# A change to a kernel

A Trainium2 kernel in raw Bass. Each change is traced through the code before it is run; then its result is given, and at the end why.

## The inputs

The reference program's inputs, by name, type and shape:

~~~text
L0_attn_x: float32 [4, 2048, 256]
L0_attn_W_in: float32 [256, 264]
L0_attn_b_in: float32 [264]
L0_attn_W_g: float32 [264, 8]
L0_attn_b_g: float32 [8]
L0_attn_W_out: float32 [264, 256]
L0_attn_b_out: float32 [256]
L0_ffn_wg: float32 [32, 256]
L0_ffn_w1: float32 [32, 256, 256]
L0_ffn_w2: float32 [32, 256, 256]
L0_ffn_w3: float32 [32, 256, 256]
L0_ffn_sw1: float32 [256, 256]
L0_ffn_sw2: float32 [256, 256]
L0_ffn_sw3: float32 [256, 256]
~~~

## The kernel

This version passes the check below. Parts that the changes do not touch are left out, as marked.

~~~python
import concourse.bass as bass
from concourse import mybir
from contextlib import ExitStack
F32 = mybir.dt.float32
F32R = mybir.dt.float32r
BF16 = mybir.dt.bfloat16
I32 = mybir.dt.int32
U32 = mybir.dt.uint32
ALU = mybir.AluOpType
ACT = mybir.ActivationFunctionType
X = mybir.AxisListType.X
P = 128
D = 256
KD = D // P
B, S = 4, 2048
N = B * S
TILES = N // P
GT = 4
GN = GT * P
GROUPS = N // GN
SD = 8
E = 32
EG = 8
KEEP_GROUPS = 4
# ... lines 25 to 31 stand in the diff
WCOL = D + 1
FAR = 65536.0
LSC = D + E
SLOTS = 4
A_PAIRS = N // PAIR
# ... lines 37 to 44 left out
def build(nc, x, w_in, b_in, w_g, b_g, w_out, b_out, wg, w1, w2, w3, sw1, sw2, sw3, out):
    ctx = ExitStack()
    with ctx:
        def sb(name, shape, dt=F32):
            return ctx.enter_context(nc.sbuf_tensor(name, shape, dt))
        def bank(name):
            return ctx.enter_context(nc.psum_tensor(name, [P, 512], F32))
        def sem(name):
            return ctx.enter_context(nc.semaphore(name))
        slot_rows = nc.dram_tensor("slot_rows", (E * STRIDE, ROW), F32).ap()
        y_dram = nc.dram_tensor("y_sum", (N, D), F32).ap()
# ... lines 56 to 59 left out
        w_hl = [sb(f"w_hl{n}", [P, 6, KD, D], F32R) for n in range(2)]
        raw = sb("raw", [P, 3, KD * D])
        rows = [sb(f"rows{n}", [P, GT, ROW]) for n in range(SLOTS)]
        xh = sb("xh", [P, KD, GN], F32R)
        xl = sb("xl", [P, KD, GN], F32R)
        act = sb("act", [P, KD * PAIR])
        acth = sb("acth", [P, KD * PAIR], F32R)
        actl = sb("actl", [P, KD * PAIR], F32R)
        yw = sb("yw", [P, 2, D])
# ... lines 69 to 75 left out
        before = sb("before", [P, P], BF16)
# ... lines 77 to 89 left out
        logits = sb("logits", [P, GT, E])
# ... lines 91 to 99 left out
        e_marked = sb("e_marked", [P, GT, E + 4])
        meta = sb("meta", [P, 4, 2, 1 + E])
        chosen = sb("chosen", [P, GT, E], BF16)
        sel_sum = sb("sel_sum", [P, GT])
        dest_top = sb("dest_top", [P, GT, 8])
# ... lines 105 to 122 stand in the diff
            at[0] += n
            return scratch[0:parts, at[0] - n:at[0]]
        s_win = carve(P, KD * (D + SD)).rearrange("p (k c) -> p k c", k=KD)
        s_wout = carve(P, KD * D).rearrange("p (k c) -> p k c", k=KD)
        s_wout8 = carve(SD, D)
# ... lines 128 to 138 left out
        h1, h3, yb, gb = bank("h1"), bank("h3"), bank("yb"), bank("gb")
# ... lines 140 to 158 left out
        xt_ready = sem("xt_ready")
# ... lines 160 to 171 left out
        h3_ready = sem("h3_ready")
# ... lines 173 to 176 left out
        down_ready = sem("down_ready")
# ... lines 178 to 190 left out
        cnt_ready = sem("cnt_ready")
        count_step = sem("count_step")
        counts_ready = sem("counts_ready")
        zero_ready = sem("zero_ready")
        raw_loaded = sem("raw_loaded")
# ... lines 196 to 205 stand in the diff
        silu_y = sem("silu_y")
        gated = sem("gated")
        out_ready = sem("out_ready")
        out_stored = [sem(f"out_stored{n}") for n in range(SLOTS)]
        block = ctx.enter_context(nc.Block())
# ... lines 211 to 215 left out
        def y_buf(c):
            return rows[c % SLOTS][:, :, :].rearrange("p t c -> p (t c)")[:, 0:GT * D] \
                .rearrange("p (t c) -> p t c", t=GT)
        def is_zero(v):
            return isinstance(v, int) and v <= 0
        def group_loop(eng, body):
            turns = GROUPS // SLOTS - 1
            body(0, 0, 0)
            with eng.Fori(0, turns) as i:
                for n in range(1, SLOTS + 1):
                    body(i * SLOTS + n, i + n // SLOTS, n % SLOTS)
            for n in range(1, SLOTS):
                body(turns * SLOTS + n, turns, n)
# ... lines 229 to 234 left out
        def is_last(g):
            return isinstance(g, int) and g == GROUPS - 1
        def region(i):
            return slice(i * PAIR, i * PAIR + PAIR)
        def expert_loop(eng, section):
            section(0, 0, True)
            with eng.Fori(0, E // 2 - 1) as i:
# ... lines 242 to 253 stand in the diff
                if g >= SLOTS:
                    sp.wait_ge(x_loaded[g % SLOTS], 16 * (g // SLOTS))
                sp.dma_start(x_all[:, GT * g:GT * g + GT, :],
                             x_flat[GN * g:GN * g + GN, :].rearrange("(t p) c -> p t c", p=P)
                             ).then_inc(x_loaded[g % SLOTS], 16)
# ... lines 259 to 262 left out
            sp.dma_start(s_wr, wg).then_inc(setup_loaded, 16)
# ... lines 264 to 269 left out
            with sp.Fori(0, A_PAIRS) as q:
                sp.wait_ge(z_ready, 2 * q + 2)
                sp.dma_start(y_dram[bass.ds(q * PAIR, PAIR), :].rearrange("(t p) c -> p t c", p=P),
                             yw[:, :, :]).then_inc(z_stored, 16)
            def load_raw(e):
                for n, w in enumerate((w1, w3, w2)):
# ... lines 276 to 285 stand in the diff
            load_raw(0)
            sp.wait_ge(counts_ready, 1)
            sp.wait_ge(zero_ready, 1)
# ... lines 289 to 327 stand in the diff
            for c in range(GROUPS):
                if c >= SLOTS:
                    sp.wait_ge(out_stored[c % SLOTS], 16 * (c // SLOTS))
                sp.dma_start(y_buf(c), y_dram[GN * c:GN * c + GN, :].rearrange("(t p) c -> p t c", p=P)
                             ).then_inc(y_loaded[c % SLOTS], 16)
            for n in range(SLOTS):
                sp.wait_ge(out_stored[n], 16 * (GROUPS // SLOTS))
        @block.gpsimd
        def _(pool):
            pool.memset(ident[:, :], 0.0).then_inc(consts_ready, 1)
            pool.memset(before[:, :], 0.0).then_inc(consts_ready, 1)
            pool.memset(ones[:, :], 1.0).then_inc(consts_ready, 1)
            pool.iota(first_row_f[:, :], [[STRIDE, E]], 0, 0, allow_small_or_imprecise_dtypes=True).then_inc(consts_ready, 1)
            pool.iota(row_limit[:, :], [[STRIDE, E]], CAP, 0, allow_small_or_imprecise_dtypes=True).then_inc(consts_ready, 1)
# ... lines 342 to 346 left out
            pool.affine_select(out=before[:, :], in_=before[:, :], compare_op=ALU.is_ge, fill=1.0, base=0,
# ... lines 348 to 355 left out
            slot_bound = pool.to_reg(E * STRIDE - 1)
            token_bound = pool.to_reg(N - 1)
            def hold(sm, value):
                pool.wait_ge(sm, value)
                pool.sem_inc(held, 1)
            for n in range(SLOTS):
                pool.dma_start(primer[0:1, :], wg[n:n + 1, 0:1]).then_inc(scattered[n], 16)
                pool.wait_ge(scattered[n], 16)
            def scatter(g, turn, slot):
                hold(dispatch_ready, g + 1)
                for t in range(GT):
                    for k in range(K):
                        ins = pool.indirect_dma_start(
                            slot_rows, bass.IndirectOffsetOnAxis(dest_idx[slot][:, t, k:k + 1], 0),
                            rows[slot][:, t, :], None, bounds_check=slot_bound, oob_is_err=False)
# ... lines 371 to 400 stand in the diff
                pool.dma_start(out_flat[GN * c:GN * c + GN, :].rearrange("(t p) c -> p t c", p=P), y_buf(c)
                               ).then_inc(out_stored[c % SLOTS], 16)
        @block.tensor
        def _(pe):
# ... lines 405 to 414 left out
            for k in range(KD):
                last = nc.tensor.transpose(h1[:, k * E:k * E + E], s_wr[:, k * P:k * P + P], ident[0:E, 0:E])
            last.then_inc(setup_pe, 1)
# ... lines 418 to 423 left out
            for m in range(KD):
                for j in range(KD):
                    mm(yb[:, m * SD:m * SD + SD], s_wint[:, j, m * P:m * P + P], s_wg[:, j, :], start=(j == 0), stop=False)
                mm(yb[:, m * SD:m * SD + SD], s_wint8[:, m * P:m * P + P], s_wg8, start=False, stop=True)
# ... lines 428 to 436 left out
            pe.wait_ge(wh_ready, 3)
            pe.wait_ge(wl_ready, 3)
            def transposes(rows_t):
                for k in range(KD):
                    for t in range(2):
                        last = nc.tensor.transpose(xt[:, k * PAIR + t * P:k * PAIR + t * P + P],
                                                   rows_t[:, t, k * P:k * P + P], ident[:, :])
                last.then_inc(xt_ready, 1)
            def up(p, wts, cols, between=None):
                pe.wait_ge(xh_ready, p + 1)
                pe.wait_ge(xl_ready, p + 1)
                for n, (dst, taken, made) in enumerate(((h1, silu_ready, h1_ready), (h3, act_ready, h3_ready))):
                    if not is_zero(p):
                        pe.wait_ge(taken, p)
                    for m in range(KD):
                        for k in range(KD):
                            out = dst[:, m * PAIR:m * PAIR + PAIR]
                            high = wts[:, 2 * n, k, m * P:m * P + P]
                            low = wts[:, 2 * n + 1, k, m * P:m * P + P]
                            mm(out, high, xh[:, k, cols], start=(k == 0), stop=False)
                            mm(out, low, xh[:, k, cols], start=False, stop=False)
                            ins = mm(out, high, xl[:, k, cols], start=False, stop=(k == KD - 1))
                    ins.then_inc(made, 1)
                    if n == 0 and between is not None:
                        between()
            def down(p, wts, taken):
                for sm, v in taken:
                    if not is_zero(v):
                        pe.wait_ge(sm, v)
                for t in range(2):
                    pe.wait_ge(acth_ready, 2 * p + t + 1)
                    pe.wait_ge(actl_ready, 2 * p + t + 1)
                    for k in range(KD):
                        c = k * PAIR + t * P
                        dst = yb[:, t * D:t * D + D]
                        mm(dst, acth[:, c:c + P], wts[:, 4, k, :], start=(k == 0), stop=False)
                        mm(dst, acth[:, c:c + P], wts[:, 5, k, :], start=False, stop=False)
                        ins = mm(dst, actl[:, c:c + P], wts[:, 4, k, :], start=False, stop=(k == KD - 1))
                ins.then_inc(down_ready, 1)
            def positions(g):
                pe.wait_ge(chosen_ready, g + 1)
                pe.wait_ge(seen_ready, g + 1)
                if not is_zero(g):
                    pe.wait_ge(pos_taken, g)
                for t in range(GT):
                    mm(pos[:, t, :], before[:, :], chosen[:, t, :], start=True, stop=False)
# ... lines 483 to 487 left out
            def s_and_logits(p, i):
                for t in range(2):
                    dst = ls[t]
                    if not is_zero(p):
                        pe.wait_ge(ls_taken, 2 * p - 1 + t)
                    cols = slice(i * PAIR + t * P, i * PAIR + t * P + P)
# ... lines 494 to 499 left out
                for t in range(2):
                    cols = slice(i * PAIR + t * P, i * PAIR + t * P + P)
                    mm(ls[t][:, 0:D], state_hl[:, cols], wo[:, :], start=False, stop=True).then_inc(ls_ready, 1)
            def transpose_tokens(p, i, slot):
                pe.wait_ge(xn_ready, 2 * p + 2)
                if not is_zero(p):
                    pe.wait_ge(xh_ready, p)
                    pe.wait_ge(xl_ready, p)
                transposes(rows[slot][:, 2 * i:2 * i + 2, :])
            def gate_inputs(p, i):
                pe.wait_ge(xh_ready, p + 1)
                pe.wait_ge(xl_ready, p + 1)
                if not is_zero(p):
# ... lines 513 to 515 left out
                for k in range(KD):
                    mm(gb[0:40, 0:PAIR], wgh[:, k, :], xh[:, k, cols], start=(k == 0), stop=False)
                    mm(gb[0:40, 0:PAIR], wgl[:, k, :], xh[:, k, cols], start=False, stop=False)
                    ins = mm(gb[0:40, 0:PAIR], wgh[:, k, :], xl[:, k, cols], start=False, stop=(k == KD - 1))
# ... lines 520 to 523 left out
            def group(g, turn, slot):
                for i in range(2):
# ... lines 526 to 529 left out
                    if not is_zero(p):
                        down(p - 1, w_hl[1], [(z_ready, 2 * p - 2)])
                    if has_next:
                        gate_inputs(p + 1, 1 - i)
                    if i == 1 and not is_zero(g):
                        positions(g - 1)
                    up(p, w_hl[1], region(i))
                    if has_next:
                        s_and_logits(p + 1, 1 - i)
            group_loop(pe, group)
            down(A_PAIRS - 1, w_hl[1], [(z_ready, 2 * A_PAIRS - 2)])
# ... lines 541 to 570 stand in the diff
            n_setup = [0]
            def done(ins):
                n_setup[0] += 1
                ins.then_inc(setup_act, 1)
            sc.wait_ge(setup_pe, 1)
            done(av(s_wint, xt[:, :].rearrange("p (j c) -> p j c", j=KD), ACT.Copy))
            done(av(wch[:, :, D:LSC], h1[:, 0:KD * E].rearrange("p (k e) -> p k e", k=KD), ACT.Copy))
            sc.wait_ge(dve_consts, DVE_CONSTS)
            done(av(wgh[:, :, 32:40], s_win[:, :, D:D + SD], ACT.Copy))
            done(av(wo[0:SD, :], s_wout8, ACT.Copy))
            done(av(wo[32:32 + SD, :], s_wout8, ACT.Copy))
            sc.wait_ge(setup_pe, 2)
# ... lines 583 to 591 stand in the diff
            def norm_sd(chunk, cols=slice(None)):
                sc.wait_ge(var_ready, chunk + 1)
                av(sd[:, cols], sd[:, cols], ACT.Sqrt).then_inc(sd_ready, 1)
            def normalise(g, turn, slot, tiles):
                sc.wait_ge(norm_ready, norm_chunk(turn, slot))
                if not is_zero(turn):
                    sc.wait_ge(scattered[slot], turn * SCATTERS + 16)
                for t in tiles:
                    c = norm_column(slot) + t
                    av(rows[slot][:, t, 0:D], x_all[:, bass.ds(g * GT + t, 1), :].rearrange("p a c -> p (a c)"),
                       ACT.Identity, bias=shift[:, c:c + 1], scale=rstd[:, c:c + 1]).then_inc(xn_ready, 1)
            def exps(g):
                sc.wait_ge(centred, g + 1)
                av(ex[:, :, :], ex[:, :, :], ACT.Exp).then_inc(exp_ready, 1)
            def take_ls(p, i, g):
                for t in range(2):
                    n = 2 * p + t
                    sc.wait_ge(ls_ready, n + 1)
                    if i == 0 and t == 0 and not is_zero(g):
                        sc.wait_ge(centred, g)
                    av(s_all[:, bass.ds(n, 1), :].rearrange("p a c -> p (a c)"), ls[t][:, 0:D], ACT.Copy)
                    av(logits[:, 2 * i + t, :], ls[t][:, D:LSC], ACT.Copy).then_inc(ls_taken, 1)
            def xhigh(p, cols, wait=None):
                sc.wait_ge(xt_ready, p + 1)
                if wait is not None:
                    sc.wait_ge(*wait)
                av(xh[:, :, cols], xt[:, :].rearrange("p (k t) -> p k t", k=KD), ACT.Copy).then_inc(xh_ready, 1)
            def silu(p):
                sc.wait_ge(h1_ready, p + 1)
                if not is_zero(p):
                    sc.wait_ge(actl_ready, 2 * p)
                av(act[:, :], h1[:, :], ACT.Silu).then_inc(silu_ready, 1)
            def act_high(p):
                sc.wait_ge(act_ready, p + 1)
                if not is_zero(p):
                    sc.wait_ge(down_ready, p)
                for t in range(2):
                    av(tile_cols(acth, t), tile_cols(act, t), ACT.Copy).then_inc(acth_ready, 1)
            def take_z(p):
                sc.wait_ge(down_ready, p + 1)
                if not is_zero(p):
                    sc.wait_ge(z_stored, 16 * p)
                for t in range(2):
                    av(yw[:, t, :], yb[:, t * D:t * D + D], ACT.Copy).then_inc(z_ready, 1)
            def gates(p):
                sc.wait_ge(gb_ready, p + 1)
                if is_zero(p):
                    sc.wait_ge(wl_ready, 3)
                else:
                    sc.wait_ge(states_ready, p)
                av(gate, gb[0:SD, 0:PAIR], ACT.Tanh, bias=gate_bias[:, :], scale=0.5).then_inc(tanh_ready, 1)
                sc.wait_ge(tanh_ready, p + 1)
                av(omg, gate, ACT.Copy, bias=0.5, scale=-0.5).then_inc(omg_ready, 1)
                sc.wait_ge(omg_ready, p + 1)
                av(gate, gate, ACT.Copy, bias=0.5, scale=0.5).then_inc(gate_ready, 1)
            def states_high(p, i):
                sc.wait_ge(states_ready, p + 1)
                if not is_zero(p - 1):
                    sc.wait_ge(ls_ready, 2 * p - 2)
# ... lines 651 to 654 left out
            xhigh(0, region(0))
# ... lines 656 to 659 left out
            def group(g, turn, slot):
                for i in range(2):
                    p = g * 2 + i
                    has_next = i == 0 or not is_last(g)
                    if has_next:
                        xhigh(p + 1, region(1 - i), None if is_zero(p) else (h3_ready, p))
                    if i == 0 and not is_zero(g):
# ... lines 667 to 669 left out
                    if not is_zero(p):
                        take_z(p - 1)
                    silu(p)
# ... lines 673 to 676 left out
                    act_high(p)
                    if has_next:
                        take_ls(p + 1, 1 - i, g + i)
                    if i == 1 and slot == 0 and not is_zero(g):
                        norm_sd(turn + 1)
            group_loop(sc, group)
# ... lines 683 to 707 stand in the diff
                av(y_buf(c), y_buf(c), ACT.Silu).then_inc(silu_y, 1)
        @block.vector
        def _(ve):
            v = nc.vector
# ... lines 712 to 739 left out
            done(v.tensor_scalar(gate_bias[:, :], gb[0:SD, 0:1], s_bg, 0.5, ALU.add, ALU.mult))
            ve.wait_ge(setup_act, 8)
            done(v.tensor_tensor(wcl[:, :, 0:D], h3[:, :].rearrange("p (k c) -> p k c", k=KD),
                                 wch[:, :, 0:D].bitcast(F32), ALU.subtract))
            done(v.tensor_tensor(wgl[:, :, 0:SD], yb[:, 0:KD * SD].rearrange("p (k c) -> p k c", k=KD),
# ... lines 745 to 756 stand in the diff
            def statistics(g, turn, slot):
                ve.wait_ge(x_loaded[slot], turn * 16 + 16)
                if not is_zero(g):
                    ve.wait_ge(mean_ready, g * GT)
                for t in range(GT):
                    tile = g * GT + t
                    if not isinstance(g, int):
                        tile = nc.s_assert_within(tile, 0, TILES - 1, skip_runtime_bounds_check_because=
                                                  "the last turn skips the groups behind the last one")
                    v.bn_stats(stats[:, t, :], x_all[:, bass.ds(tile, 1), :].rearrange("p a c -> p (a c)")
# ... lines 767 to 770 left out
            def variances(groups, cols=slice(None)):
                ve.wait_ge(mean_ready, groups * GT)
                v.tensor_scalar(sd[:, cols], mean_var[:, cols, 1], EPS_LN, None, ALU.add).then_inc(var_ready, 1)
            def scale_and_shift(chunk, groups, cols=slice(None)):
# ... lines 775 to 780 left out
                v.tensor_scalar(half_var[:, cols], mean_var[:, cols, 1], -0.5, -0.5 * EPS_LN, ALU.mult, ALU.add)
                link(v.reciprocal(rstd0[:, cols], sd[:, cols]))
                link(v.tensor_tensor(newton[:, cols], rstd0[:, cols], rstd0[:, cols], ALU.mult))
                link(v.tensor_tensor(newton[:, cols], newton[:, cols], half_var[:, cols], ALU.mult))
                if not is_zero(groups):
                    ve.wait_ge(xn_ready, groups * GT)
                link(v.scalar_tensor_tensor(rstd[:, cols], newton[:, cols], 1.5, rstd0[:, cols], ALU.add, ALU.mult))
                v.scalar_tensor_tensor(shift[:, cols], mean_var[:, cols, 0], -1.0, rstd[:, cols], ALU.mult, ALU.mult
                                       ).then_inc(norm_ready, 1)
            def statistics_ahead(g, turn, slot):
                ahead = (g + LEAD, turn + (slot + LEAD) // SLOTS, (slot + LEAD) % SLOTS)
                if isinstance(g, int):
                    return
                if slot in (3, 0):
                    with ve.If(turn < GROUPS // SLOTS - (2 if slot else 1)):
# ... lines 796 to 801 left out
            def xlow(p, cols, wait=None):
                ve.wait_ge(xh_ready, p + 1)
                if wait is not None:
                    ve.wait_ge(*wait)
                v.tensor_tensor(xl[:, :, cols], xt[:, :].rearrange("p (k t) -> p k t", k=KD),
                                xh[:, :, cols].bitcast(F32), ALU.subtract).then_inc(xl_ready, 1)
            def gate_act(p):
                ve.wait_ge(h3_ready, p + 1)
                ve.wait_ge(silu_ready, p + 1)
                v.tensor_tensor(act[:, :], act[:, :], h3[:, :], ALU.mult).then_inc(act_ready, 1)
            def act_low(p):
                if not is_zero(p):
                    ve.wait_ge(down_ready, p)
                for t in range(2):
                    ve.wait_ge(acth_ready, 2 * p + t + 1)
                    v.tensor_tensor(tile_cols(actl, t), tile_cols(act, t), tile_cols(acth, t).bitcast(F32),
                                    ALU.subtract).then_inc(actl_ready, 1)
            def recurrence(p, i, starts):
                ve.wait_ge(gate_ready, p + 1)
                v.scalar_tensor_tensor(omg, gb[32:32 + SD, 0:PAIR], b_in_state[:, :], omg, ALU.add, ALU.mult
                                       ).then_inc(gated_in, 1)
                if not is_zero(p):
                    ve.wait_ge(states_ready, p)
                    if not is_zero(p - 1):
# ... lines 826 to 828 left out
                before = GN - 1 if i == 0 else PAIR - 1
                v.tensor_tensor_scan(states[:, region(i)], gate, omg, 0.0 if starts else states[:, before:before + 1],
                                     ALU.mult, ALU.add).then_inc(states_ready, 1)
# ... lines 832 to 845 left out
            def route_centre(g):
# ... lines 847 to 849 left out
                route_link(g, v.reduce_max(top[:, :], logits[:, :, :], X))
                v.tensor_tensor(ex[:, :, :], logits[:, :, :], over(top[:, :].unsqueeze(2), [P, GT, E]), ALU.subtract
                                ).then_inc(centred, 1)
            def route_groups(g, slot):
# ... lines 854 to 862 left out
                v.tensor_copy(rows[slot][:, :, TOK], token[:, bass.ds(g * GT, GT)])
# ... lines 864 to 870 left out
            def route_experts(g):
                mark_best(g, g_marked, g_max, g_top)
                route_link(g, v.tensor_scalar(g_keep[:, :, :], g_marked[:, :, 0:EG], MARK, -4.0, ALU.is_lt, ALU.mult))
                route_unlinked(g, v.tensor_tensor(masked[:, :, 0:E].rearrange("p t (g e) -> p t g e", g=EG),
                                                  ex[:, :, :].rearrange("p t (g e) -> p t g e", g=EG),
                                                  over(g_keep[:, :, :].unsqueeze(3), [P, GT, EG, E // EG]), ALU.add))
# ... lines 877 to 883 left out
            def route_weights(g, slot):
                ve.wait_ge(chosen_ready, g + 1)
                route_link(g, v.tensor_tensor(sel[:, :, :], ex[:, :, :], chosen[:, :, :], ALU.mult))
                route_link(g, v.reduce_sum(sel_sum[:, :], sel[:, :, :], X))
                route_link(g, v.scalar_tensor_tensor(sel_sum[:, :], total[:, :], EPS_W, sel_sum[:, :], ALU.mult, ALU.add))
                route_link(g, v.reciprocal(sel_sum[:, :], sel_sum[:, :]))
                v.tensor_tensor(rows[slot][:, :, WCOL:ROW], sel[:, :, :],
                                over(sel_sum[:, :].unsqueeze(2), [P, GT, E]), ALU.mult).then_inc(route_step, 1)
                step[0] += 1
            def route_place(g):
# ... lines 894 to 896 left out
                v.scalar_tensor_tensor(dest[:, :, :], dest[:, :, :], FAR, pos, ALU.mult, ALU.add).then_inc(pos_taken, 1)
# ... lines 898 to 900 left out
                route_unlinked(g, v.scalar_tensor_tensor(dest[:, :, :], dest[:, :, :], 1.0, chosen[:, :, :],
                                                         ALU.add, ALU.mult))
            def route_send(g, slot):
# ... lines 904 to 908 left out
                v.tensor_scalar(dest_idx[slot][:, :, :], dest_top[:, :, 0:K], -1.0, None, ALU.add
                                ).then_inc(dispatch_ready, 1)
                v.tensor_tensor(seen[:, :], seen[:, :], seen_new[:, :], ALU.add).then_inc(seen_ready, 1)
# ... lines 912 to 920 left out
            xlow(0, region(0))
            recurrence(0, 0, True)
            states_low(0, 0)
            def group(g, turn, slot):
                before_slot = (slot - 1) % SLOTS
                for i in range(2):
                    p = g * 2 + i
                    has_next = i == 0 or not is_last(g)
                    if has_next:
                        xlow(p + 1, region(1 - i), None if is_zero(p) else (h3_ready, p))
                    if i == 0:
                        if slot == 1:
                            scale_and_shift(turn + 1, g + 1)
                        if not is_zero(g):
                            route_groups(g - 1, before_slot)
                    elif not is_zero(g):
                        statistics_ahead(g, turn, slot)
                        route_weights(g - 1, before_slot)
                    if has_next:
                        recurrence(p + 1, 1 - i, i == 1 and slot == SLOTS - 1)
                    if not is_zero(g):
# ... lines 942 to 947 left out
                    gate_act(p)
                    if i == 1:
                        if not is_zero(g):
                            route_send(g - 1, before_slot)
                        route_centre(g)
                    act_low(p)
                    if i == 0 and not is_zero(g):
# ... lines 955 to 964 left out
            v.memset(rows[1][:, 0:2, 0:TOK], 0.0)
            v.memset(rows[1][:, 0:2, WCOL:ROW], 0.0)
            v.memset(rows[1][:, 0:2, TOK:TOK + 1], FAR).then_inc(zero_ready, 1)
            ve.wait_ge(cnt_ready, 1)
            steps = [0]
            def count_link(ins):
                steps[0] += 1
# ... lines 972 to 1024 stand in the diff
                ve.wait_ge(gated, c + 1)
                v.tensor_tensor(y_buf(c), y_buf(c), x_all[:, GT * c:GT * c + GT, :], ALU.add).then_inc(out_ready, 1)
SETUP_ACT = 8
SETUP_DVE = 8
# ... lines 1029 to 1045 left out
~~~

## The check

Each version is built for the chip and then run in the instruction-level simulator with its race detector on. The run must end, and the outputs must be finite and agree with the reference within bounds. A version can fail by a data race, a semaphore race, a deadlock, NaN or inf, wrong values, a read of memory that it has not written, or a refusal by the build. The simulator fills memory that was never written with NaN and refuses most reads of bytes that still belong to an earlier tile. The race detector takes semaphore waits and drains, with what follows from them, as order. Queue order serves between TensorE's matmuls and transposes, except in the row-tile case below; on another engine it does not order a compute instruction's write after an earlier compute instruction's read, whatever the distance. It also counts as data races, when nothing orders them, two engines on one PSUM bank and 32-partition quadrant, reads included; two matmuls from different row tiles of one tiling mode into one bank and quadrant; and two Pool instructions in which different Q7 cores both read or both write the same 16 partitions, the cores being counted from each operand's start partition. A wait on an engine's compute instruction covers its earlier compute instructions. Most reads of SBUF or PSUM bytes last written under another tensor's name are refused, padding included.

## Change 1, to the kernel above

~~~diff
--- before.py
+++ after.py
@@ -25,7 +25,7 @@
 K = 4
 CAP = int(1.25 * N * K / E)
 PAIR = 2 * P
-PAIRS_MAX = CAP // PAIR
+PAIRS = CAP // PAIR - 1
 STRIDE = CAP + PAIR
 ROW = D + 1 + E
 TOK = D
@@ -105,18 +105,21 @@
         dest_idx = [sb(f"dest_idx{n}", [P, GT, K], U32) for n in range(SLOTS)]
         seen_new = sb("seen_new", [P, E])
         seen = sb("seen", [P, E], BF16)
-        n_pairs = sb("n_pairs", [1, E], I32)
+        has_fifth = sb("has_fifth", [1, E], I32)
+        n_zeros = sb("n_zeros", [1, E], I32)
         n_rows = sb("n_rows", [1, E], I32)
-        y_idx = sb("y_idx", [P, 2], U32)
+        y_idx = sb("y_idx", [P, 3, 2], U32)
         pad = sb("pad", [P, 1])
         primer = sb("primer", [2, 1])
         gate, omg, states = raw[0:SD, 0, 0:PAIR], raw[0:SD, 1, 0:PAIR], raw[0:SD, 2, :]
         half_var, rstd0, newton = (raw[:, 0, PAIR + n * SLOTS * GT:PAIR + (n + 1) * SLOTS * GT] for n in range(3))
         sel = raw[:, 0, 2 * PAIR - GT * E:].rearrange("p (t e) -> p t e", t=GT)
         dest = raw[:, 1, PAIR:PAIR + GT * E].rearrange("p (t e) -> p t e", t=GT)
-        counts, n_pairs_f, n_tmp = (logits[:, n, :] for n in range(3))
+        counts, n_zeros_f, n_tmp = (logits[:, n, :] for n in range(3))
         zero_rows = rows[1][:, 0:2, :]
-        row_in = rows[0]
+        row_in = [rows[0][:, 0:2, :], rows[0][:, 2:4, :], rows[2][:, 0:2, :]]
+        y_out = [yw[:, :, :]] + [rows[3][:, :, :].rearrange("p t c -> p (t c)")[:, n * 2 * D:(n + 1) * 2 * D]
+                                 .rearrange("p (t c) -> p t c", t=2) for n in range(2)]
         scratch = s_all[:, :, :].rearrange("p t c -> p (t c)")
         at = [0]
         def carve(parts, n):
@@ -196,10 +199,10 @@
         wh_ready = sem("wh_ready")
         wl_ready = sem("wl_ready")
         zeros_stored = sem("zeros_stored")
-        row_loaded = sem("row_loaded")
+        row_loaded = [sem(f"row_loaded{n}") for n in range(3)]
         meta_taken = sem("meta_taken")
         y_ready = sem("y_ready")
-        added = [sem(f"added{n}") for n in range(2)]
+        added = [sem(f"added{n}") for n in range(3)]
         held = sem("held")
         sums_done = sem("sums_done")
         y_loaded = [sem(f"y_loaded{n}") for n in range(SLOTS)]
@@ -242,12 +245,34 @@
                 section(i * 2 + 1, 1, False)
                 section(i * 2 + 2, 0, False)
             section(E - 1, 1, False)
-        def pair_loop(eng, e, first, inner):
-            n = eng.value_load(n_pairs[0:1, bass.ds(e, 1)], min_val=1, max_val=PAIRS_MAX)
-            first()
-            with eng.If(n > 1):
-                with eng.Fori(1, n) as _:
-                    inner()
+        def row_buffer(slot):
+            return 2 if slot == PAIRS else slot % 2
+        def row_fills(e, slot):
+            return 2 * e + slot // 2 + 1 + slot % 2
+        def y_buffer(slot):
+            return 2 if slot == PAIRS else (slot + 1) % 2
+        def y_uses(e, slot):
+            return 2 * e + slot // 2 - (slot + 1) % 2
+        class PairCounter:
+            def __init__(self, eng, name):
+                self.eng, self.pairs, self.fifths = eng, eng.alloc_register(name + "_pair"), \
+                    eng.alloc_register(name + "_fifth")
+                eng.reg_mov(self.pairs, 0)
+                eng.reg_mov(self.fifths, 0)
+            def now(self):
+                return self.eng.snap(self.pairs)
+            def fifths_now(self):
+                return self.eng.snap(self.fifths)
+            def next(self, slot):
+                self.eng.reg_add(self.pairs, self.pairs, 1)
+                if slot == PAIRS:
+                    self.eng.reg_add(self.fifths, self.fifths, 1)
+        def slots(eng, e, body):
+            fifth = eng.value_load(has_fifth[0:1, bass.ds(e, 1)], min_val=0, max_val=1)
+            for slot in range(PAIRS):
+                body(slot)
+            with eng.If(fifth > 0):
+                body(PAIRS)
         @block.sync
         def _(sp):
             def load_x(g):
@@ -276,10 +301,18 @@
                     sp.dma_start(raw_view(n),
                                  w[bass.ds(e, 1), :, :].rearrange("a (k p) n -> p (a k) n", p=P)
                                  ).then_inc(raw_loaded, 16)
+            zeros = sp.alloc_register("sp_zeros")
+            sp.reg_mov(zeros, 0)
             def store_zeros(e):
                 n = sp.value_load(n_rows[0:1, bass.ds(e, 1)], min_val=0, max_val=CAP)
-                sp.dma_start(slot_rows[bass.ds(e * STRIDE + n, PAIR), :].rearrange("(t p) c -> p t c", p=P),
-                             zero_rows).then_inc(zeros_stored, 16)
+                stores = sp.value_load(n_zeros[0:1, bass.ds(e, 1)], min_val=1, max_val=PAIRS)
+                with sp.Fori(0, stores) as j:
+                    row = nc.s_assert_within(e * STRIDE + n + j * PAIR, 0, E * STRIDE - PAIR,
+                                             skip_runtime_bounds_check_because="the last store starts before the "
+                                             "fifth pair, or there is one store, behind at most CAP rows")
+                    sp.dma_start(slot_rows[bass.ds(row, PAIR), :].rearrange("(t p) c -> p t c", p=P),
+                                 zero_rows).then_inc(zeros_stored, 16)
+                    sp.reg_add(zeros, zeros, 16)
             sp.wait_ge(state_low, A_PAIRS)
             sp.wait_ge(state_high2, A_PAIRS)
             sp.wait_ge(dispatch_ready, GROUPS)
@@ -289,39 +322,49 @@
             store_zeros(0)
             for n in range(SLOTS):
                 sp.wait_ge(scattered[n], 16 + SCATTERS * (GROUPS // SLOTS))
-            sp.wait_ge(zeros_stored, 16)
-            pair = sp.alloc_register("sp_pair")
-            sp.reg_mov(pair, 1)
-            def copy_rows(e, j):
-                sp.dma_start(row_in[:, 0:2, :],
-                             slot_rows[bass.ds(e * STRIDE + j * PAIR, PAIR), :].rearrange("(t p) c -> p t c", p=P)
-                             ).then_inc(row_loaded, 16)
-            def load_rows(e, j):
-                q = sp.snap(pair)
-                sp.wait_ge(xt_ready, q + A_PAIRS)
-                sp.wait_ge(meta_taken, q)
-                copy_rows(e, j)
-                sp.reg_add(pair, pair, 1)
-            def section(e, following):
-                n = sp.value_load(n_pairs[0:1, bass.ds(e, 1)], min_val=1, max_val=PAIRS_MAX)
-                if following:
+            count = PairCounter(sp, "sp")
+            def load_rows(e, j, buf, started=2, zeros_too=False):
+                q = count.now()
+                row = e * STRIDE + j * PAIR
+                if not isinstance(row, int):
+                    row = sp.snap(row)
+                before_last = sp.snap(q - 1)
+                before_last_xt = sp.snap(q + (A_PAIRS - 1))
+                stored = sp.snap(zeros)
+                if zeros_too:
+                    sp.wait_ge(zeros_stored, stored)
+                if started >= 2:
+                    sp.wait_ge(xt_ready, before_last_xt)
+                    sp.wait_ge(meta_taken, before_last)
+                sp.dma_start(row_in[buf], slot_rows[bass.ds(row, PAIR), :]
+                             .rearrange("(t p) c -> p t c", p=P)).then_inc(row_loaded[buf], 16)
+                count.next(0)
+            def section(e, first, last):
+                fifth = sp.value_load(has_fifth[0:1, bass.ds(e, 1)], min_val=0, max_val=1)
+                load_rows(e, 1, row_buffer(0), 1 if first else 2)
+                if not last:
                     sp.wait_ge(wh_ready, e * 3 + 6)
                     sp.wait_ge(wl_ready, e * 3 + 6)
                     load_raw(e + 1)
                     store_zeros(e + 1)
-                with sp.If(n > 1):
-                    with sp.Fori(1, n) as j:
-                        load_rows(e, j)
-                if following:
-                    sp.wait_ge(zeros_stored, e * 16 + 32)
-                    load_rows(e + 1, 0)
-                else:
-                    load_rows(0, 0)
-            copy_rows(0, 0)
-            with sp.Fori(0, E - 1) as e:
-                section(e, True)
-            section(E - 1, False)
-            q = sp.snap(pair)
+                load_rows(e, 2, row_buffer(1))
+                load_rows(e, 3, row_buffer(2))
+                def next_first(slot):
+                    if last:
+                        load_rows(0, 0, row_buffer(slot))
+                    else:
+                        load_rows(e + 1, 0, row_buffer(slot), zeros_too=True)
+                with sp.If(fifth > 0):
+                    load_rows(e, 4, row_buffer(3))
+                    next_first(4)
+                with sp.If(fifth < 1):
+                    next_first(3)
+            load_rows(0, 0, 1, 0, zeros_too=True)
+            section(0, True, False)
+            with sp.Fori(1, E - 1) as e:
+                section(e, False, False)
+            section(E - 1, False, True)
+            q = count.now()
             sp.wait_ge(xt_ready, q + A_PAIRS)
             sp.wait_ge(meta_taken, q)
             sp.wait_ge(sums_done, 1)
@@ -371,30 +414,32 @@
                         ins.then_inc(scattered[slot], 16)
             group_loop(pool, scatter)
             pool.wait_ge(z_stored, 16 * A_PAIRS)
-            for t in range(2):
-                pool.dma_start(primer[t:t + 1, :], wg[t:t + 1, 0:1]).then_inc(added[t], 16)
-            pair = pool.alloc_register("pool_pair")
-            pool.reg_mov(pair, 0)
-            def add_pair(p):
+            pool.dma_start(primer[0:1, :], wg[0:1, 0:1]).then_inc(added[2], 16)
+            count = PairCounter(pool, "pool")
+            def add_pair(slot):
+                p = count.now()
+                buf = y_buffer(slot)
                 for t in range(2):
-                    hold(y_ready, 2 * p + t + 3)
+                    hold(y_ready, 2 * p + t + 1)
                     pool.indirect_dma_start(
-                        y_dram, bass.IndirectOffsetOnAxis(y_idx[:, t:t + 1], 0), yw[:, t, :], None,
-                        bounds_check=token_bound, oob_is_err=False, compute_op=ALU.add).then_inc(added[t], 16)
-                pool.reg_add(pair, pair, 1)
-            def section(e, slot, is_first):
-                def first():
-                    p = pool.snap(pair)
-                    if not is_first:
-                        for t in range(2):
-                            pool.wait_ge(added[t], p * 16 + 16)
-                    add_pair(p)
-                pair_loop(pool, e, first, lambda: add_pair(pool.snap(pair)))
+                        y_dram, bass.IndirectOffsetOnAxis(y_idx[:, buf, t:t + 1], 0), y_out[buf][:, t, :], None,
+                        bounds_check=token_bound, oob_is_err=False, compute_op=ALU.add).then_inc(added[buf], 16)
+                count.next(slot)
+            def all_added(e):
+                for slot in (0, 1):
+                    pool.wait_ge(added[y_buffer(slot)], 32 * (y_uses(e, slot) + (slot == 0)))
+                pool.wait_ge(added[2], 32 * count.fifths_now() + 16)
+            def section(e, w_slot, is_first):
+                def body(slot):
+                    if not (is_first and slot == 0):
+                        add_pair(slot)
+                    if slot == 0 and not is_first:
+                        all_added(e)
+                slots(pool, e, body)
             pool.wait_ge(counts_ready, 1)
             expert_loop(pool, section)
-            p = pool.snap(pair)
-            for t in range(2):
-                pool.wait_ge(added[t], p * 16 + 16)
+            add_pair(0)
+            all_added(E)
             pool.sem_inc(sums_done, 1)
             for c in range(GROUPS):
                 pool.wait_ge(out_ready, c + 1)
@@ -541,30 +586,33 @@
             positions(GROUPS - 1)
             pe.wait_ge(seen_ready, GROUPS + 1)
             mm(cnt, ones[:, :], seen[:, :], start=True, stop=True).then_inc(cnt_ready, 1)
-            pair = pe.alloc_register("pe_pair")
-            pe.reg_mov(pair, 0)
-            def look_ahead(q):
-                pe.wait_ge(row_loaded, q * 16 + 16)
+            count = PairCounter(pe, "pe")
+            def look_ahead(q, buf, fills):
+                pe.wait_ge(row_loaded[buf], fills * 16)
                 pe.wait_ge(xh_ready, q + A_PAIRS)
                 pe.wait_ge(xl_ready, q + A_PAIRS)
-                transposes(row_in)
-            def down_before(q, wts):
-                down(q + (A_PAIRS - 1), wts, [(y_ready, q * 2)])
-            look_ahead(0)
+                transposes(row_in[buf])
+            def down_before(q, wts, taken=True):
+                down(q + (A_PAIRS - 1), wts, [(y_ready, q * 2 - 2)] if taken else [])
+            look_ahead(0, 1, 1)
             pe.wait_ge(z_ready, 2 * A_PAIRS)
             pe.wait_ge(counts_ready, 1)
-            def section(e, slot, is_first):
-                def one_pair(before_slot):
-                    q = pe.snap(pair)
-                    up(q + A_PAIRS, w_hl[slot], bass.ds((q % 2) * PAIR, PAIR), lambda: look_ahead(q + 1))
-                    if before_slot is not None:
-                        down_before(q, w_hl[before_slot])
-                    pe.reg_add(pair, pair, 1)
+            def section(e, w_slot, is_first):
+                def body(slot):
+                    q = count.now()
+                    fills = count.fifths_now() + 1 if slot == PAIRS else row_fills(e, slot)
+                    up(q + A_PAIRS, w_hl[w_slot], bass.ds((q % 2) * PAIR, PAIR),
+                       lambda: look_ahead(q + 1, row_buffer(slot), fills))
+                    if slot > 0:
+                        down_before(q, w_hl[w_slot], not (is_first and slot == 1))
+                    elif not is_first:
+                        down_before(q, w_hl[1 - w_slot])
+                    count.next(slot)
                 pe.wait_ge(wh_ready, e * 3 + 6)
                 pe.wait_ge(wl_ready, e * 3 + 6)
-                pair_loop(pe, e, lambda: one_pair(None if is_first else 1 - slot), lambda: one_pair(slot))
+                slots(pe, e, body)
             expert_loop(pe, section)
-            down_before(pe.snap(pair), w_hl[1])
+            down_before(count.now(), w_hl[1])
         @block.scalar
         def _(sc):
             av = nc.scalar.activation
@@ -583,9 +631,9 @@
             done(av(wch[:, :, 0:D], h3[:, :].rearrange("p (k c) -> p k c", k=KD), ACT.Copy))
             done(av(wgh[:, :, 0:SD], yb[:, 0:KD * SD].rearrange("p (k c) -> p k c", k=KD), ACT.Copy))
             done(av(wo[96:97, :], ls[0][0:1, 0:D], ACT.Copy))
-            def split_high(wts, loads):
+            def split_high(wts, loads, matrices=range(3)):
                 sc.wait_ge(raw_loaded, loads)
-                for n in range(3):
+                for n in matrices:
                     av(wts[:, 2 * n, :, :], raw_view(n), ACT.Copy).then_inc(wh_ready, 1)
             split_high(w_hl[1], 48)
             assert n_setup[0] == SETUP_ACT
@@ -683,25 +731,22 @@
             exps(GROUPS - 1)
             take_z(A_PAIRS - 1)
             split_high(w_hl[0], 96)
-            pair = sc.alloc_register("act_pair")
-            sc.reg_mov(pair, 0)
+            count = PairCounter(sc, "act")
             xhigh(A_PAIRS, region(0), (h3_ready, A_PAIRS - 1))
             sc.wait_ge(counts_ready, 1)
-            def one_pair():
-                q = sc.snap(pair)
-                p = q + A_PAIRS
-                silu(p)
-                xhigh(p + 1, bass.ds(((q + 1) % 2) * PAIR, PAIR), (h3_ready, p))
-                act_high(p)
-                sc.reg_add(pair, pair, 1)
-            def section(e, slot, is_first):
-                def first():
-                    p = sc.snap(pair) + A_PAIRS
-                    one_pair()
-                    if not (isinstance(e, int) and e == E - 1):
-                        sc.wait_ge(down_ready, p)
-                        split_high(w_hl[1 - slot], e * 48 + 144)
-                pair_loop(sc, e, first, one_pair)
+            def section(e, w_slot, is_first):
+                def body(slot):
+                    q = count.now()
+                    p = q + A_PAIRS
+                    silu(p)
+                    xhigh(p + 1, bass.ds(((q + 1) % 2) * PAIR, PAIR), (h3_ready, p))
+                    act_high(p)
+                    if slot < 3 and not (isinstance(e, int) and e == E - 1):
+                        if slot == 0:
+                            sc.wait_ge(down_ready, p)
+                        split_high(w_hl[1 - w_slot], e * 48 + 144, (slot,))
+                    count.next(slot)
+                slots(sc, e, body)
             expert_loop(sc, section)
             for c in range(GROUPS):
                 sc.wait_ge(y_loaded[c % SLOTS], 16 * (c // SLOTS) + 16)
@@ -745,12 +790,12 @@
                                  wgh[:, :, 0:SD].bitcast(F32), ALU.subtract))
             done(v.tensor_tensor(bias_low.bitcast(F32R), ls[0][0:1, 0:D], wo[96:97, :].bitcast(F32), ALU.subtract))
             assert n_setup[0] == SETUP_DVE
-            def split_low(wts, splits):
-                ve.wait_ge(wh_ready, splits)
-                for n in range(3):
+            def split_low(wts, splits, matrices=range(3)):
+                for n in matrices:
+                    ve.wait_ge(wh_ready, splits + n)
                     v.tensor_tensor(wts[:, 2 * n + 1, :, :], raw_view(n), wts[:, 2 * n, :, :].bitcast(F32),
                                     ALU.subtract).then_inc(wl_ready, 1)
-            split_low(w_hl[1], 3)
+            split_low(w_hl[1], 1)
             def settled(sm, value):
                 ve.wait_ge(sm, value)
                 v.memset(pad[:, :], 0.0)
@@ -972,53 +1017,54 @@
                 ins.then_inc(count_step, 1)
                 ve.wait_ge(count_step, steps[0])
             count_link(v.tensor_scalar(counts, cnt, float(CAP), None, ALU.min))
-            count_link(v.tensor_scalar(n_pairs_f, counts, float(PAIR), 1.0, ALU.is_gt, ALU.add))
-            for m in range(2, PAIRS_MAX):
-                count_link(v.tensor_scalar(n_tmp, counts, float(PAIR * m), None, ALU.is_gt))
-                count_link(v.tensor_tensor(n_pairs_f, n_pairs_f, n_tmp, ALU.add))
+            count_link(v.tensor_scalar(n_zeros_f, counts, float(PAIR), 1.0, ALU.is_lt, ALU.add))
+            for m in range(2, PAIRS):
+                count_link(v.tensor_scalar(n_tmp, counts, float(PAIR * m), None, ALU.is_lt))
+                count_link(v.tensor_tensor(n_zeros_f, n_zeros_f, n_tmp, ALU.add))
             count_link(v.tensor_copy(n_rows[:, :], counts[0:1, :]))
-            v.tensor_copy(n_pairs[:, :], n_pairs_f[0:1, :]).then_inc(counts_ready, 1)
-            split_low(w_hl[0], 6)
-            pair = ve.alloc_register("dve_pair")
-            ve.reg_mov(pair, 0)
-            def take_meta(q):
-                ve.wait_ge(row_loaded, q * 16 + 16)
+            count_link(v.tensor_copy(n_zeros[:, :], n_zeros_f[0:1, :]))
+            v.tensor_scalar(has_fifth[:, :], counts[0:1, :], float(PAIR * PAIRS), None, ALU.is_gt
+                            ).then_inc(counts_ready, 1)
+            split_low(w_hl[0], 4)
+            count = PairCounter(ve, "dve")
+            def take_meta(q, buf, fills):
+                ve.wait_ge(row_loaded[buf], fills * 16)
                 v.tensor_copy(meta[:, bass.ds(q % 4, 1), :, :].rearrange("p a t c -> p (a t) c"),
-                              row_in[:, 0:2, TOK:ROW]).then_inc(meta_taken, 1)
-            def take_y_before(q, e):
+                              row_in[buf][:, :, TOK:ROW]).then_inc(meta_taken, 1)
+            def take_y_before(q, e, buf, uses):
                 ve.wait_ge(meta_taken, q)
                 ve.wait_ge(down_ready, q + A_PAIRS)
+                if not is_zero(uses):
+                    ve.wait_ge(added[buf], uses)
                 for t in range(2):
-                    ve.wait_ge(added[t], q * 16)
                     m = meta[:, bass.ds((q + 3) % 4, 1), t, :].rearrange("p a c -> p (a c)")
-                    v.tensor_copy(y_idx[:, t:t + 1], m[:, 0:1])
-                    v.tensor_scalar(yw[:, t, :], yb[:, t * D:t * D + D], m[:, bass.ds(e + 1, 1)], None, ALU.mult
-                                    ).then_inc(y_ready, 1)
+                    v.tensor_copy(y_idx[:, buf, t:t + 1], m[:, 0:1])
+                    v.tensor_scalar(y_out[buf][:, t, :], yb[:, t * D:t * D + D], m[:, bass.ds(e + 1, 1)], None,
+                                    ALU.mult).then_inc(y_ready, 1)
             ve.wait_ge(z_stored, 16 * A_PAIRS)
-            v.memset(pad[:, :], 0.0).then_inc(y_ready, 2)
-            take_meta(0)
+            take_meta(0, 1, 1)
             xlow(A_PAIRS, region(0), (h3_ready, A_PAIRS - 1))
             ve.wait_ge(counts_ready, 1)
-            def one_pair(e_before):
-                q = ve.snap(pair)
-                p = q + A_PAIRS
-                take_meta(q + 1)
-                xlow(p + 1, bass.ds(((q + 1) % 2) * PAIR, PAIR), (h3_ready, p))
-                gate_act(p)
-                if e_before is not None:
-                    take_y_before(q, e_before)
-                act_low(p)
-                ve.reg_add(pair, pair, 1)
-            def section(e, slot, is_first):
-                def first():
-                    p = ve.snap(pair) + A_PAIRS
-                    one_pair(None if is_first else e - 1)
-                    if not (isinstance(e, int) and e == E - 1):
-                        ve.wait_ge(down_ready, p)
-                        split_low(w_hl[1 - slot], e * 3 + 9)
-                pair_loop(ve, e, first, lambda: one_pair(e))
+            def section(e, w_slot, is_first):
+                def body(slot):
+                    q = count.now()
+                    p = q + A_PAIRS
+                    fifths = count.fifths_now()
+                    take_meta(q + 1, row_buffer(slot), fifths + 1 if slot == PAIRS else row_fills(e, slot))
+                    xlow(p + 1, bass.ds(((q + 1) % 2) * PAIR, PAIR), (h3_ready, p))
+                    gate_act(p)
+                    if not (is_first and slot == 0):
+                        take_y_before(q, e - 1 if slot == 0 else e, y_buffer(slot),
+                                      fifths * 32 + 16 if slot == PAIRS else y_uses(e, slot) * 32)
+                    act_low(p)
+                    if slot < 3 and not (isinstance(e, int) and e == E - 1):
+                        if slot == 0:
+                            ve.wait_ge(down_ready, p)
+                        split_low(w_hl[1 - w_slot], e * 3 + 7, (slot,))
+                    count.next(slot)
+                slots(ve, e, body)
             expert_loop(ve, section)
-            take_y_before(ve.snap(pair), E - 1)
+            take_y_before(count.now(), E - 1, y_buffer(0), y_uses(E, 0) * 32)
             for c in range(GROUPS):
                 ve.wait_ge(silu_y, c + 1)
                 v.tensor_tensor(y_buf(c), y_buf(c), s_all[:, GT * c:GT * c + GT, :], ALU.mult).then_inc(gated, 1)
~~~

### Trace

1. Hunks in order.
   - Constants: PAIRS = 1280//256 - 1 = 4.
   - Buffers: `has_fifth`, `n_zeros`, `y_idx` [P,3,2]; `row_in` gets 3 views (rows0 twice, rows2), `y_out` gets 3 (yw, two in rows3).
   - Semaphores: `row_loaded` x3, `added` x3.
   - Helpers: buffer and use formulas, `PairCounter`, `slots` (four fixed slots, fifth under If).
   - SP: several zero stores per expert, loads two ahead.
   - Pool: adds shifted by one slot, `all_added`.
   - PE: look-ahead by buffer, `y_ready` threshold q*2-2.
   - ACT and DVE: one weight matrix split in each of slots 0 to 2; DVE count arithmetic; `take_meta` and `take_y_before` by buffer.

2. Do the zero stores cover every row that is loaded? `n_zeros_f` is 1 + [c<256] + [c<512] + [c<768]. For c=0 that is 4 stores, rows 0..1023. For c=256 it is 3, rows 256..1023. For c=700 it is 2, 700..1211. For c=1000 it is 1, 1000..1255. For c=1280 it is 1, 1280..1535. Slots 0 to 3 read rows 0..1023; slot 4 is read only for c>1024, rows 1024..1279, covered by c+256 > 1279. The largest end is 1536 = STRIDE, so neither the next expert nor `E * STRIDE` is crossed. Scattered rows lie below c, so stores and scatters touch different rows.

3. Are zeros landed before a load reads them? `zeros` grows by 16 per store; `load_rows(..., zeros_too=True)` snaps it and waits for the total issued, at the first load of each expert. Later loads of that expert follow on SP. Several stores share the semaphore, but the wait is for the full total, as the Trainium skill's DMA page requires (a partial count says nothing about which bytes landed). zero_rows is rows1, which neither `row_in` nor `y_out` uses.

4. Do producer and consumers agree on row buffers? SP: load (0,0) into buffer 1; section: (e,1) to 0, (e,2) to 1, (e,3) to 0; then with a fifth, (e,4) to 1 and (e+1,0) to 2; without, (e+1,0) to 1. Consumers use `row_buffer(slot)`: 0,1,0,1 and 2 for slot 4. Fill numbers for e=0: slot 0 gives 1 and slot 2 gives 2 on buffer 0; slot 1 gives 2 and slot 3 gives 3 on buffer 1, behind initial fill 1. For e=1: 3,4 and 4,5. For e=31: 63,64 and 64,65. Buffer 2 uses fifths+1, read before `count.next`. All agree.

5. Can a load overwrite rows still being read? Load q waits for `xt_ready` q+31 and `meta_taken` q-1, which is consumption of load q-2. Without a fifth a buffer repeats after 2 loads. With one, (e,4) in buffer 1 and (e+1,2) are 3 apart; (e,3) in 0 and (e+1,1) are 3 apart. Load 1 has no wait but is the first in buffer 0. The final wait uses q = all loads. At q=0 `q - 1` is snapped but no wait uses it; how the builder handles a negative snap is not shown.

6. Were rows2, rows3 and the second half of rows0 free at the start? SP waits on `scattered[n]` for all four before its first load. DVE's first write to rows3 follows `take_meta`, which waits on `row_loaded`, so it sits behind those waits. The transposes of those rows precede dispatch through the logits. Closed.

7. y buffers: `y_buffer` gives 1,0,1,0 and 2. Prior uses: e=0 slot 1 has 0, slot 2 has 0, slot 3 has 1; e=1 slot 0 has 1, slot 1 has 2, slot 2 has 2. A hand count agrees. Each use is two DMAs, 32. DVE waits `added[buf]` for 32*uses; no later add is issued until DVE raises `y_ready`, so the total is exact. Buffer 2: primer 16, wait fifths*32+16. The same waits protect `y_idx[:, buf, ...]`. yw is free through `z_stored`, 16*A_PAIRS.

8. Pool: is `y_ready` aligned after the offset of 2 was removed? Pool's first add runs in e=0 slot 1 with p=0 and holds at 1 and 2; DVE's `take_y_before` at q=1 makes 1 and 2. Middle, p=70: holds 141 and 142, made at q=71. The last add follows the loop, as DVE's last take does.

9. Can accumulates on one token overlap? The skill's DMA page says an accumulate loses a write landing between its read and write. Slot 0 of section e adds the last pair of e-1, then `all_added(e)` waits: buffer 1, 32*(2e-1+1)=64e; buffer 0, 64e; buffer 2, everything issued. At e=1 both are 64, matching two uses each. Only then are adds of expert e issued. Within an expert each token occurs once, and pads carry FAR = 65536, beyond `token_bound`.

10. PSUM yb: PE's down at counter q waits `y_ready` 2q-2. At q=2 that is 2, the take at q=1. At q=1 the list is empty, but `z_ready` 2*A_PAIRS is awaited earlier. Does the removed memset leave a gap? Only its increment is lost, and all thresholds shift with it.

11. meta reuse: `take_meta(q+1)` overwrites what `take_y_before(q-2)` read. DVE's `act_low` in trip q-1 waits `down_ready` q-1+32, and that down waited `y_ready` 2q-4, which take q-2 raised. This orders the write without queue order.

12. Weight splits: slot 0 waits `down_ready` p, the last use of the other w_hl. The thresholds e*3+7+n give 7,8,9 at e=0, after 6 for expert 0; `split_low(w_hl[1], 1)` gives 1,2,3 and `(w_hl[0], 4)` gives 4,5,6. PE's e*3+6 for e=1 is 9. Could SP stall the raw load? It waits for wh and wl of expert e, finished in section e-1 slot 2, with loads (e,0) and (e,1) already issued. In slot 0 ACT needs `raw_loaded`, issued after load (e,1) only. ACT splits after `act_high`, and DVE splits after `act_low`, so no cycle.

13. Operands: rows3 halves end at float 1024 of 1156; tensor names keep their writers; `has_fifth` is a comparison cast to I32 and closes `counts_ready`, which every engine awaits before `value_load`. SBUF grows by under 200 bytes a partition, three semaphores are added. Register use by the extra snaps on SP cannot be counted from the printed lines.

14. Weighing: no fault is found. The riskiest new access is the overlapped accumulate into `y_dram` from three buffers, closed by `all_added(e)` with 64e and the fifths total. What remains is builder behaviour over registers and the unused snap. The forecast is a pass.

Verdict before the run: it passes the check (chance of passing: 80 in 100).

### Result

The version was refused by the build.

~~~text
negative_wait: it waits on a semaphore against a negative constant, or a register that may be negative, for which a chip waits for ever: leave such a wait out: ['PE_tmp_3148', 'PE_tmp_3237', 'PE_tmp_3334', 'PE_tmp_3460', 'PE_tmp_3553', 'PE_tmp_3642', 'PE_tmp_3735', 'PE_tmp_3832', 'PE_tmp_3951', 'PE_tmp_4044', 'PE_tmp_4133', 'PE_tmp_4226', 'PE_tmp_4323', 'PE_
loaded_wait: it waits on a semaphore against a value that is loaded from memory and that nothing bounds; a chip waits for ever on a negative one: load it with value_load(min_val=, max_val=), which asserts them, or wait against max(value, 0): ['PE_tmp_3148', 'PE_tmp_3237', 'PE_tmp_3334', 'PE_tmp_3460', 'PE_tmp_3553', 'PE_tmp_3642', 'PE_tmp_3735', 'PE_tmp_3832', 'PE_tmp_3951', 'PE_tmp_4044', 'PE_tmp_4133', 'PE_tmp_4226', 'PE_tmp_4323', 'PE_
~~~

## Trying a fix

Both messages, cut at the end, name the same PE temporaries as far as printed. From `PE_tmp_3148` they come as three, then five a section: the rhythm of `down_before`, called in slots 2 to 4 of the first section and in every slot later. Its new `q * 2 - 2` starts from a `PairCounter` register set to 0. Execution first reaches it at q=2, value 2, but nothing proves that to the build. Removing the DVE `memset` that raised `y_ready` by 2 made this subtraction necessary. Restoring that offset, with Pool's holds moved by 2, needs no new register. SP's `sp.snap(q - 1)`, awaited on `meta_taken`, has the same form, though no SP name is printed. Starting SP's count behind its first load supplies that value without subtraction.

~~~diff
--- before.py
+++ after.py
@@ -329,6 +329,5 @@
                 if not isinstance(row, int):
                     row = sp.snap(row)
-                before_last = sp.snap(q - 1)
-                before_last_xt = sp.snap(q + (A_PAIRS - 1))
+                before_last_xt = sp.snap(q + A_PAIRS)
                 stored = sp.snap(zeros)
                 if zeros_too:
@@ -336,8 +335,9 @@
                 if started >= 2:
                     sp.wait_ge(xt_ready, before_last_xt)
-                    sp.wait_ge(meta_taken, before_last)
+                    sp.wait_ge(meta_taken, q)
                 sp.dma_start(row_in[buf], slot_rows[bass.ds(row, PAIR), :]
                              .rearrange("(t p) c -> p t c", p=P)).then_inc(row_loaded[buf], 16)
-                count.next(0)
+                if started:
+                    count.next(0)
             def section(e, first, last):
                 fifth = sp.value_load(has_fifth[0:1, bass.ds(e, 1)], min_val=0, max_val=1)
@@ -366,6 +366,6 @@
             section(E - 1, False, True)
             q = count.now()
-            sp.wait_ge(xt_ready, q + A_PAIRS)
-            sp.wait_ge(meta_taken, q)
+            sp.wait_ge(xt_ready, q + (A_PAIRS + 1))
+            sp.wait_ge(meta_taken, q + 1)
             sp.wait_ge(sums_done, 1)
             for c in range(GROUPS):
@@ -421,5 +421,5 @@
                 buf = y_buffer(slot)
                 for t in range(2):
-                    hold(y_ready, 2 * p + t + 1)
+                    hold(y_ready, 2 * p + t + 3)
                     pool.indirect_dma_start(
                         y_dram, bass.IndirectOffsetOnAxis(y_idx[:, buf, t:t + 1], 0), y_out[buf][:, t, :], None,
@@ -594,5 +594,5 @@
                 transposes(row_in[buf])
             def down_before(q, wts, taken=True):
-                down(q + (A_PAIRS - 1), wts, [(y_ready, q * 2 - 2)] if taken else [])
+                down(q + (A_PAIRS - 1), wts, [(y_ready, q * 2)] if taken else [])
             look_ahead(0, 1, 1)
             pe.wait_ge(z_ready, 2 * A_PAIRS)
@@ -1043,4 +1043,5 @@
                                     ALU.mult).then_inc(y_ready, 1)
             ve.wait_ge(z_stored, 16 * A_PAIRS)
+            v.memset(pad[:, :], 0.0).then_inc(y_ready, 2)
             take_meta(0, 1, 1)
             xlow(A_PAIRS, region(0), (h3_ready, A_PAIRS - 1))
~~~

Every counter wait now adds to a register that starts at 0. `y_ready` stands at 2 + 2q after the take at q, so PE's `q * 2` covers the previous take and Pool's first hold is 3. SP's load 2 still awaits `meta_taken` 1 and `xt_ready` 33; its final wait gains the load left uncounted. The main risk is a second fault behind the refusal: races were not reported, and the message is cut. Chance of passing: 72 in 100.

The patched version passed the check.

The run confirms that the patch cures the fault for the check; the patched version was not run on a chip. Its waits give the same order as before and no overlap is lost. The cause lists `down_before` calls in "slots 2 to 4 of the first section"; slot 1 calls it too, without the wait, through `not (is_first and slot == 1)`. The SP hunks were not tested alone, so their need is not proven. Not every counter wait adds to its register: PE's `q * 2` multiplies it and SP's wait on `meta_taken` takes `q` itself; none of them subtracts.

## Why change 1 failed

The builder's rule goes by the range that a waited register can be shown to have, not by the values that it holds when the wait executes. In PE's wait the Python flag `taken` leaves the first wait out, but it does not bound the register. The second message calls the value loaded from memory, while the printed `q` is a counted register; why the build calls it so is not shown, and the patched version drew neither message.

Before the change, `v.memset(pad[:, :], 0.0).then_inc(y_ready, 2)` lifted the semaphore by 2, so PE could wait on `q * 2` without a subtraction. The executed thresholds of the changed version were already non-negative; the patched version keeps their order and shifts only the offsets from which the waits count.

On a chip. The build refuses this version, so no program exists and nothing reaches a chip.

The trace in hindsight. Step 10 went wrong. It checked `y_ready` 2q-2 at q=2 and noted that the list is empty at q=1, then closed on the executed values and never asked what range the register `q` carries. Its question about the deleted memset, "Does the removed memset leave a gap?", stopped at the shifted thresholds.

Step 5 came close: it saw `sp.snap(q - 1)` negative at q=0, but set it aside because no wait uses the snap there, and left the builder's handling open, as step 14 repeats. The same expression is awaited in later calls, so step 14 is wrong to call the snap unused, and the same test was not applied to PE. Step 14's "no fault is found" is false for the same reasons. Step 13 mentioned register use but no sign. The printed `eng.reg_mov(self.pairs, 0)` next to `q * 2 - 2` was enough to raise the question. The zero stores, fills, buffer uses and `all_added` totals of steps 2, 4, 7 and 9 stand, and the patched version leaves them as they were.

To carry over. When a wait's threshold comes from a register, as when a subtraction replaces a semaphore's head start, check the range that the register can be shown to have, not only the values at which the wait executes: the builder refuses a wait on a register that may be negative, or on a value loaded from memory that nothing bounds.
